# A change to a kernel

A Trainium2 kernel in raw Bass. Each change is traced through the code before it is run; then its result is given, and at the end why.

## The kernel

This version passes the check below. Parts that the changes do not touch are left out, as marked.

~~~python
from contextlib import ExitStack
import concourse.bass as bass
from concourse import mybir
ALU = mybir.AluOpType
ACT = mybir.ActivationFunctionType
AX = mybir.AxisListType
F32 = mybir.dt.float32
F16 = mybir.dt.float16
I16 = mybir.dt.int16
U16 = mybir.dt.uint16
RMAX = bass.bass_isa.ReduceOp.absmax
P = 128
EPS = 1e-5
WS = 16.0
FS = 256.0
MS = 64.0
HD = 16
NH = 16
PAIRS = NH // 2
QMAX = 32767.0
LEVELS = 65536.0
# ... lines 22 to 27 stand in the diff
    xv = x.rearrange("b (p t) d -> b p t d", t=KT)
    cv = ctx.rearrange("b (p t) d -> b p t d", t=KT)
    ov = out.rearrange("b (p t) d -> b p t d", t=KT)
    qk_dram = nc.dram_tensor("qk_dram", (3, 4, 2, HD, 4 * KT * S), F16, kind="Internal").ap()
    rec_dram = nc.dram_tensor("rec_dram", (3, 4, 4 * S), F32, kind="Internal").ap()
    with ExitStack() as es:
        def sb(name, shape, dt):
            return es.enter_context(nc.sbuf_tensor(name, shape, dt))
        def pb(name, shape, dt):
            return es.enter_context(nc.psum_tensor(name, shape, dt))
        def sem(name):
            return es.enter_context(nc.semaphore(name))
        ident = sb("ident", [P, P], F32)
        wf = {n: sb("wf_" + n, [P, 2, D], F32) for n in "qkv"}
        wh = {n: sb("wh_" + n, [P, 2, D], F16) for n in "qkv"}
        wl = {n: sb("wl_" + n, [P, 2, D], F16) for n in "qkv"}
        wof = sb("wof", [P, 4, D], F32)
        woh = sb("woh", [P, 4, D], F16)
# ... lines 46 to 52 stand in the diff
        tg = sb("tg", [P, 1], F32)
        tgs = sb("tgs", [P, 1], F32)
        half = sb("half", [P, KT], F32)
        xt = sb("xt", [P, 3, KT, D], F32)
        ct = sb("ct", [P, KT, D], F32)
        xn = sb("xn", [P, KT, D], F32)
        stats = sb("stats", [P, KT, 6], F32)
        mv = sb("mv", [P, KT, 2], F32)
        ve = sb("ve", [P, KT], F32)
        rstd = sb("rstd", [P, KT], F32)
        xh = sb("xh", [P, 2, S], F16)
        xl = sb("xl", [P, 2, S], F16)
        ch = sb("ch", [P, 2, S], F16)
        cl = sb("cl", [P, 2, S], F16)
        qk = sb("qk", [P, 4, 2, S], F16)
        kst = sb("kst", [97, 3, PAIRS, S], F16)
        qst = sb("qst", [97, 3, 2, PAIRS, S], F16)
        vt = sb("vt", [P, 3, KT, NH, 32], F32)
        negm = sb("negm", [P, 3, KT, NH], F32)
        mrow = sb("mrow", [8, 2, S], F16)
        pt = sb("pt", [P, 2, 2, KT, 2, S], F32)
        ot = sb("ot", [P, 3, 4, S], F32)
        den = sb("den", [P, 32], F32)
        rec = sb("rec", [P, 32], F32)
        recb = sb("recb", [P, 4, S], F32)
        at = sb("at", [P, 4, S], F32)
        ah = sb("ah", [P, 4, S], F16)
        al = sb("al", [P, 4, S], F16)
        xr = sb("xr", [P, KT, D], F32)
        xb = sb("xb", [P, KT, D], F32)
        y = sb("y", [P, KT, D], F32)
        stats2 = sb("stats2", [P, KT, 6], F32)
        mv2 = sb("mv2", [P, KT, 2], F32)
        ve2 = sb("ve2", [P, KT], F32)
        rstd2 = sb("rstd2", [P, KT], F32)
# ... lines 88 to 100 stand in the diff
        weights_split = sem("weights_split")
        gate_done = sem("gate_done")
        gate_scaled = sem("gate_scaled")
        bias_ready = sem("bias_ready")
        x_loaded = sem("x_loaded")
        c_loaded = sem("c_loaded")
        stats_done = sem("stats_done")
        mv_done = sem("mv_done")
        ve_done = sem("ve_done")
        rstd_done = sem("rstd_done")
        xn_ready = sem("xn_ready")
        xt_done = sem("xt_done")
        xh_done = sem("xh_done")
        xl_done = sem("xl_done")
        ct_done = sem("ct_done")
        ch_done = sem("ch_done")
        cl_done = sem("cl_done")
        q_done = sem("q_done")
        qh_done = sem("qh_done")
        ql_done = sem("ql_done")
        k_done = sem("k_done")
        kh_done = sem("kh_done")
        kl_done = sem("kl_done")
# ... lines 124 to 126 left out
        s_done = sem("s_done")
        max_done = sem("max_done")
        mt_done = sem("mt_done")
        mh_done = sem("mh_done")
        ma_loaded = sem("ma_loaded")
        mb_loaded = sem("mb_loaded")
        st_done = sem("st_done")
        exp_done = sem("exp_done")
        v_done = sem("v_done")
        v_taken = sem("v_taken")
        pv_done = sem("pv_done")
        ot_taken = sem("ot_taken")
        den_loaded = sem("den_loaded")
        rec_done = sem("rec_done")
        rec_written = sem("rec_written")
# ... lines 142 to 148 left out
        y_done = sem("y_done")
# ... lines 150 to 153 left out
        rstd2_done = sem("rstd2_done")
        ln_done = sem("ln_done")
        ln_stored = sem("ln_stored")
        lmax_tmp = sem("lmax_tmp")
        lmax_done = sem("lmax_done")
        counts = {e.engine: e.alloc_register("count") for e in (nc.gpsimd, nc.sync, nc.scalar, nc.vector)}
        def count(n):
            return max(n, 0) if isinstance(n, int) else n
        def held(eng, n):
            if isinstance(n, int):
                return max(n, 0)
            eng.reg_mov(counts[eng.engine], n)
            eng.wait_ge(ident_set, 1)
            return counts[eng.engine]
        def upto(it, k):
# ... lines 169 to 174 stand in the diff
                    body(it, it % 3)
            with eng.Fori(FIRST, LAST - 1, 3) as i:
                for d in range(3):
                    body(i + d, (FIRST + d) % 3)
            for it in SPAN:
                if it > LAST:
                    body(it, it % 3)
# ... lines 182 to 200 stand in the diff
                    sp.wait_ge(y_done, held(sp, upto(it, -2)))
                    sp.dma_start(ov[it - 2], y[:]).then_inc(y_stored, 16)
# ... lines 203 to 209 stand in the diff
                if has(it, -1):
                    sp.wait_ge(ot_taken, held(sp, 2 * upto(it, -1)))
                    sp.wait_ge(rec_done, held(sp, upto(it, -2)))
                    sp.dma_start(den[:], ot[HD:P:32, n].rearrange("p u q -> p (u q)")).then_inc(den_loaded, 16)
                if has(it, 0):
                    sp.wait_ge(mh_done, held(sp, 2 * it + 2))
                    for r in range(2):
                        sp.dma_start(qst[96:97, b, r, 4:8, :], mrow[4 * r:4 * r + 4, 1, :]).then_inc(mb_loaded, 16)
                if has(it, -1):
                    sp.wait_ge(rec_done, held(sp, upto(it, -1)))
                    sp.dma_start(rec_dram[n].rearrange("c (g w) -> (c g) w", w=32), rec[:]).then_inc(rec_written, 16)
# ... lines 221 to 227 stand in the diff
                    sp.wait_ge(rec_written, held(sp, 16 * upto(it, -1)))
                    sp.wait_ge(at_done, held(sp, upto(it, -2)))
                    sp.dma_start(recb[:].rearrange("p u q -> p (u q)"),
                                 rec_dram[n].rearrange("c (o w) -> c o w", o=1).broadcast_to((4, 32, 4 * S))
                                 ).then_inc(rec_loaded, 16)
                kd = kst[:, n].rearrange("p j q -> p (j q)")
                qd = [qst[:, n, r].rearrange("p j q -> p (j q)") for r in range(2)]
                if has(it, 2):
                    sp.wait_ge(stack_loaded, held(sp, 128 * upto(it, -1)))
                    for i, (ready, written) in enumerate(((qh_done, q_written), (ql_done, q_written), (kh_done, k_written), (kl_done, k_written))):
# ... lines 238 to 245 stand in the diff
                                     ).then_inc(stack_loaded, 16)
                        sp.dma_start(qd[r][lo + 2 * HD:lo + 3 * HD], qk_dram[n, 1, r]).then_inc(stack_loaded, 16)
                if has(it, 1):
                    sp.wait_ge(mh_done, held(sp, 2 * it + 3))
                    for r in range(2):
                        sp.dma_start(qst[96:97, (b + 1) % 3, r, 0:4, :], mrow[4 * r:4 * r + 4, 0, :]).then_inc(ma_loaded, 16)
                if has(it, 2):
                    sp.wait_ge(k_written, held(sp, 32 * upto(it, 2)))
                    for r in range(2):
                        lo = 48 * r
                        sp.dma_start(kd[lo:lo + 2 * HD], qk_dram[n, 2:4, r]).then_inc(stack_loaded, 16)
                        sp.dma_start(kd[lo + 2 * HD:lo + 3 * HD], qk_dram[n, 2, r]).then_inc(stack_loaded, 16)
            iterations(nc.sync, body)
            sp.wait_ge(y_stored, 16 * NB)
            sp.wait_ge(ln_stored, 16 * NB)
        @block.tensor
        def _(pe):
            def split_product(o, lh, ll, rh, rl, last):
                terms = [(l, r, k) for l, r in ((lh, rh), (lh, rl), (ll, rh)) for k in range(last)]
# ... lines 265 to 288 stand in the diff
                    for c in range(4):
                        mm = nc.tensor.matmul(pv_ps[32 * c:32 * c + 32, u % 2, :],
                                              vt[:, b, kt, 8 * (c // 2) + 2 * u + c % 2, :],
# ... lines 292 to 348 stand in the diff
                    if has(it, 1):
                        n = (b + 1) % 3
                        if j == 0:
                            pe.wait_ge(stack_loaded, 128 * upto(it, 1))
                        for tt in range(KT):
                            pe.wait_ge(max_done, count(16 * (it + 1) + 2 * j + tt - 1))
                            for r in range(2):
                                mm = nc.tensor.matmul(s_ps[tt][:, r, :], qst[0:96, n, r, j, tt * P:(tt + 1) * P],
                                                      kst[0:96, n, j, :], start=True, stop=True)
                            mm.then_inc(s_done, 1)
                    if has(it, 0):
                        if j == 0:
# ... lines 361 to 371 stand in the diff
                        if j == 2:
                            pe.wait_ge(v_taken, count(it + 1))
                        values(it, b, j // 2 - 1)
            iterations(nc.tensor, body)
        @block.scalar
        def _(act):
            act.wait_ge(g_loaded, 16)
            nc.scalar.activation(tg[:], gx[:], ACT.Tanh).then_inc(gate_done, 1)
# ... lines 380 to 386 stand in the diff
                act.wait_ge(pv_done, count(4 * bat + 2 * hf + 2))
                act.wait_ge(at_done, count(bat - 2))
                nc.scalar.copy(ot[:, b, 2 * hf:2 * hf + 2, :], pv_ps[:]).then_inc(ot_taken, 1)
# ... lines 390 to 431 stand in the diff
                        take(it, b, 0)
# ... lines 433 to 533 stand in the diff
            nc.gpsimd.memset(ident[:], 0.0).then_inc(ident_set, 1)
            pool.wait_ge(ident_set, 1)
            nc.gpsimd.affine_select(out=ident[:], in_=ident[:], compare_op=ALU.not_equal, fill=1.0, base=0,
                                    pattern=[[-1, P]], channel_multiplier=1).then_inc(ident_set, 1)
# ... lines 538 to 545 stand in the diff
                nc.gpsimd.tensor_tensor(out_[:], eps_out[:], half[:], ALU.pow).then_inc(second, 1)
            def body(it, b):
                n = (b + 2) % 3
# ... lines 549 to 558 stand in the diff
                                            ALU.add).then_inc(xb_done, 1)
                    pool.wait_ge(rec_loaded, held(pool, 16 * upto(it, -1)))
                    pool.wait_ge(al_done, held(pool, upto(it, -2)))
                    nc.gpsimd.tensor_tensor(at[:], ot[:, n], recb[:], ALU.mult).then_inc(at_done, 1)
# ... lines 563 to 568 stand in the diff
            pool.wait_ge(lmax_tmp, NB + 1)
def feed_forward(nc, t, out):
    NB, S, D = out.shape
    F = t["w_gate"].shape[0]
    KT = S // P
    DT = D // P
    FT = F // P
    CB = 2
    CW = CB * S
    NC = NB // CB
    PR = FT // 2
    NBLK = D // 32
    ov = out.rearrange("b (p t) d -> b p t d", t=KT)
    with ExitStack() as es:
        def sb(name, shape, dt):
            return es.enter_context(nc.sbuf_tensor(name, shape, dt))
        def sem(name):
            return es.enter_context(nc.semaphore(name))
        ident = sb("ident16", [P, P], F16)
        wgt = sb("wgt", [P, 2, DT, F], F16)
        wut = sb("wut", [P, 2, DT, F], F16)
        wdt = sb("wdt", [P, 2, FT, D], F16)
        xq = sb("xq", [P, 2, NC, DT, CW], F16)
        scal = sb("scal", [P, 32], F32)
        gx = sb("gf", [P, 1], F32)
        cmax = sb("cmax", [P, 4, NC * PR], F32)
        vmax = sb("vmax", [P, 4, 2], F32)
        ps = es.enter_context(nc.psum_tensor("pairs", [P, 4, 2, CW], F32))
# ... lines 597 to 639 left out
        def held(eng, n):
            if isinstance(n, int):
                return n
            eng.reg_mov(counts[eng.engine], n)
            eng.wait_ge(id_set, 1)
            return counts[eng.engine]
# ... lines 646 to 648 left out
        with ExitStack() as ws:
            def wb(name, shape, dt):
                return ws.enter_context(nc.sbuf_tensor(name, shape, dt))
# ... lines 652 to 762 left out
        with ExitStack() as ws:
            def wb(name, shape, dt):
                return ws.enter_context(nc.sbuf_tensor(name, shape, dt))
# ... lines 766 to 778 left out
                def project(w, done, free):
                    def body(c, d):
                        for p in range(PR):
                            pe.wait_ge(free, PR * c + p + 1)
                            for k in range(2):
                                f = 2 * p + k
                                terms = [(a, b, dt) for a, b in ((0, 0), (0, 1), (1, 0)) for dt in range(DT)]
                                for n, (a, b, dt) in enumerate(terms):
                                    mm = nc.tensor.matmul(ps[:, p, k, :], w[:, a, dt, f * P:(f + 1) * P],
                                                          xq[:, b, c, dt, :], start=n == 0, stop=n == len(terms) - 1)
                            mm.then_inc(done, 1)
                    rounds(nc.tensor, body)
# ... lines 791 to 847 left out
            def _(dve):
# ... lines 849 to 874 left out
                def gate(c, d):
                    for p in range(PR):
                        dve.wait_ge(u_done, PR * c + p + 1)
                        nc.vector.tensor_reduce(cmax[:, 1, bass.ds(PR * c + p, 1)], ps[:, p], AX.XY, ALU.max,
                                                apply_absolute_value=True).then_inc(u_max, 1)
                    dve.wait_ge(sq_done, c + 1)
                    nc.vector.tensor_tensor(gb[:, c], ia[:, d], ib[:, d].bitcast(U16), ALU.mult).then_inc(p2_done, 1)
                    dve.wait_ge(p2_done, c + 1 + 2)
                    nc.vector.tensor_reduce(cmax[:, 2, bass.ds(c, 1)], gb[:, c], AX.XY, ALU.max,
                                            apply_absolute_value=True).then_inc(p2_max, 1)
# ... lines 885 to 890 left out
                scale(vmax[:, 1, 1:2], col(SX), 1.0 / FS, SU, KU)
                dve.wait_ge(all_max, 3)
                scale(vmax[:, 2, 1:2], col(SG), 1.0 / LEVELS, S2, K2)
                def products(c, d):
                    dve.wait_ge(qu_done, PR * c + PR + PR)
                    dve.wait_ge(q2_done, c + 1)
                    nc.vector.tensor_tensor(gb[:, c], ia[:, d], ib[:, d], ALU.mult).then_inc(p3_done, 1)
                    dve.wait_ge(p3_done, c + 1 + 2)
                    nc.vector.tensor_reduce(cmax[:, 3, bass.ds(c, 1)], gb[:, c], AX.XY, ALU.max,
                                            apply_absolute_value=True).then_inc(p3_max, 1)
# ... lines 901 to 904 left out
                nc.vector.tensor_tensor(col(KD), col(S2), col(SU), ALU.mult).then_inc(p3_max, 1)
                dve.wait_ge(p3_max, NC + 1)
                scale(vmax[:, 3, 1:2], col(KD), 1.0, S3, K3)
                dve.wait_ge(gf_tanh, 1)
                linked(nc.vector.tensor_scalar(col(KD), col(S3), col(TG), 1.0 / FS, ALU.mult, ALU.mult))
                def last(c, d):
# ... lines 911 to 914 left out
                    nc.vector.tensor_tensor(ia[:, d].bitcast(F16), ib[:, d], h3[:, d], ALU.subtract).then_inc(l3_done, 1)
                    for b in range(CB):
                        dve.wait_ge(y_loaded[d], 8 * (c - d) + 16)
                        dve.wait_ge(d_done, CB * c + b + 1 + 2 * CB)
                        nc.vector.scalar_tensor_tensor(out=yb[:, d, b, :], in0=ps[:, 3, b, :], scalar=col(KD),
                                                       in1=yb[:, d, b, :], op0=ALU.mult, op1=ALU.add).then_inc(z_done, 1)
                rounds(nc.vector, last)
            @block.gpsimd
            def _(pool):
                for i in range(4):
                    pool.wait_ge(g_max, held(pool, NC + 1 + i))
                    nc.gpsimd.partition_all_reduce(vmax[:, i, 1:2], vmax[:, i, 0:1], P, RMAX).then_inc(all_max, 1)
                def body(c, d):
                    pool.wait_ge(z_stored[d], held(pool, 8 * CB * (c - d) + 16))
# ... lines 929 to 932 left out
            def _(sp):
                def body(c, d):
                    for b in range(CB):
                        sp.wait_ge(z_done, held(sp, CB * c + b + 1 + CB))
# ... lines 937 to 941 left out
                for d in range(2):
                    sp.wait_ge(z_stored[d], held(sp, 16 * NB // 2 + 16))
def build(nc, a, out):
    NB, S, D = out.shape
    with ExitStack() as es:
        a["lnall"] = es.enter_context(nc.sbuf_tensor("lnall", [P, NB, S // P * D], F32))
        a["lnmax"] = es.enter_context(nc.sbuf_tensor("lnmax", [P, 1], F32))
# ... lines 949 to 951 left out
def kernel(x, ctx_1024, g_xattn, g_ffn, L0_xattn_Wq, L0_xattn_bq, L0_xattn_Wk, L0_xattn_bk, L0_xattn_Wv, L0_xattn_bv,
           L0_xattn_Wo, L0_xattn_bo, L0_ffn_w_gate, L0_ffn_w_up, L0_ffn_w_down):
    import numpy as np
    import concourse.bacc as bacc
    from concourse.bass_utils import run_bass_kernel_spmd
    def columns(v):
        return np.asarray(v).reshape(-1, P).T
    arrays = {
# ... lines 960 to 966 stand in the diff
    feed, aps = {}, {}
    for name, a in arrays.items():
        a = np.ascontiguousarray(a)
# ... lines 970 to 975 left out
~~~

## The check

Each version is built for the chip and then run in the instruction-level simulator with its race detector on. The run must end, and the outputs must be finite and agree with the reference within bounds. A version can fail by a data race, a semaphore race, a deadlock, NaN or inf, wrong values, a read of memory that it has not written, or a refusal by the build. The simulator fills memory that was never written with NaN and refuses most reads of bytes that still belong to an earlier tile. The race detector takes semaphore waits and drains, with what follows from them, as order. Queue order serves between TensorE's matmuls and transposes, except in the row-tile case below; on another engine it does not order a compute instruction's write after an earlier compute instruction's read, whatever the distance. It also counts as data races, when nothing orders them, two engines on one PSUM bank and 32-partition quadrant, reads included; two matmuls from different row tiles of one tiling mode into one bank and quadrant; and two Pool instructions in which different Q7 cores both read or both write the same 16 partitions, the cores being counted from each operand's start partition. A wait on an engine's compute instruction covers its earlier compute instructions. Most reads of SBUF or PSUM bytes last written under another tensor's name are refused, padding included.

## Change 1, to the kernel above

~~~diff
--- before.py
+++ after.py
@@ -22,6 +22,7 @@
 def attention(nc, t, x, ctx, out):
     NB, S, D = x.shape
     KT = S // P
+    UNITS = PAIRS * KT
     SPAN = range(-3, NB + 2)
     FIRST = 4
     LAST = FIRST + 3 * ((NB - 3 - FIRST) // 3) - 1
@@ -46,7 +47,8 @@
         wol = sb("wol", [P, 4, D], F16)
         bqk = sb("bqk", [P, 2, 2], F32)
         bqk_s = sb("bqk_s", [P, 2, 2], F32)
-        bv = sb("bv", [P, D], F32)
+        bvc = sb("bvc", [P, 4], F32)
+        bvw = sb("bvw", [P, 4, P], F32)
         bo = sb("bo", [P, D], F32)
         tbo = sb("tbo", [P, D], F32)
         gx = sb("gx", [P, 1], F32)
@@ -88,13 +90,15 @@
         ln = sb("ln", [P, KT, D], F32)
         lmax = sb("lmax", [P, 1], F32)
         s_ps = [pb(f"s_ps{i}", [P, 2, S], F32) for i in range(2)]
-        st_ps = [pb(f"st_ps{i}", [P, KT, 2, S], F32) for i in range(2)]
+        st_ps = [pb(f"st_ps{i}", [P, 2, S], F32) for i in range(3)]
         pv_ps = pb("pv_ps", [P, 2, S], F32)
-        misc = pb("misc", [P, 2, S], F32)
+        misc = [pb(f"misc{i}", [P, 2, S], F32) for i in range(2)]
         ident_set = sem("ident_set")
         consts_set = sem("consts_set")
         w_loaded = sem("w_loaded")
         wo_loaded = sem("wo_loaded")
+        bv_spread = sem("bv_spread")
+        bvo_done = sem("bvo_done")
         b_loaded = sem("b_loaded")
         g_loaded = sem("g_loaded")
         wo_zeroed = sem("wo_zeroed")
@@ -169,6 +173,8 @@
             return min(max(it + k + 1, 0), NB) if isinstance(it, int) else it + (k + 1)
         def has(it, k):
             return not isinstance(it, int) or 0 <= it + k < NB
+        def first(it, at):
+            return isinstance(it, int) and it == at
         def iterations(eng, body):
             for it in SPAN:
                 if it < FIRST:
@@ -182,19 +188,20 @@
         block = es.enter_context(nc.Block())
         @block.sync
         def _(sp):
+            sp.dma_start(xt[:, 0], xv[0]).then_inc(x_loaded, 16)
             for n in "qkv":
                 sp.dma_start(wf[n][:], t["w" + n].rearrange("(t p) e -> p t e", p=P)).then_inc(w_loaded, 16)
+            sp.dma_start(ct[:], cv[0]).then_inc(c_loaded, 16)
+            sp.dma_start(gx[:], t["gx"].rearrange("(o d) -> o d", o=1).broadcast_to((P, 1))).then_inc(g_loaded, 16)
             sp.dma_start(bqk[:, 0, :], t["bq"]).then_inc(b_loaded, 16)
             sp.dma_start(bqk[:, 1, :], t["bk"]).then_inc(b_loaded, 16)
-            sp.dma_start(bv[:], t["bv"].rearrange("(o d) -> o d", o=1).broadcast_to((P, D))).then_inc(b_loaded, 16)
             sp.dma_start(bo[:], t["bo"].rearrange("(o d) -> o d", o=1).broadcast_to((P, D))).then_inc(b_loaded, 16)
-            sp.dma_start(gx[:], t["gx"].rearrange("(o d) -> o d", o=1).broadcast_to((P, 1))).then_inc(g_loaded, 16)
-            sp.wait_ge(wo_zeroed, 1)
+            sp.wait_ge(wo_zeroed, 2)
             for c in range(4):
                 h0 = 8 * (c // 2) + c % 2
                 src = t["wo"].rearrange("(h j) n -> j h n", j=HD)[:, h0:h0 + 7:2, :]
                 sp.dma_start(wof[32 * c:32 * c + HD, :, :], src).then_inc(wo_loaded, 16)
-            sp.wait_ge(consts_set, 4)
+                sp.dma_start(bvc[32 * c:32 * c + HD, :], t["bv"][c * HD:(c + 1) * HD, :]).then_inc(wo_loaded, 16)
             def body(it, b):
                 n = (b + 2) % 3
                 if has(it, -2):
@@ -203,7 +210,7 @@
                 if has(it, -1):
                     sp.wait_ge(xb_done, held(sp, upto(it, -2)))
                     sp.dma_start(xr[:], xv[it - 1]).then_inc(xr_loaded, 16)
-                if has(it, 3):
+                if has(it, 3) and not first(it, -3):
                     sp.wait_ge(xn_ready, held(sp, upto(it, 0)))
                     sp.wait_ge(x_loaded, held(sp, 16 * upto(it, 2)))
                     sp.dma_start(xt[:, b], xv[it + 3]).then_inc(x_loaded, 16)
@@ -221,7 +228,7 @@
                 if has(it, -2):
                     sp.wait_ge(ln_done, held(sp, KT * upto(it, -2)))
                     sp.dma_start(t["lnall"][:, it - 2, :], ln[:].rearrange("p t d -> p (t d)")).then_inc(ln_stored, 16)
-                if has(it, 3):
+                if has(it, 3) and not first(it, -3):
                     sp.wait_ge(ct_done, held(sp, upto(it, 2)))
                     sp.dma_start(ct[:], cv[it + 3]).then_inc(c_loaded, 16)
                 if has(it, -1):
@@ -238,8 +245,10 @@
                         sp.wait_ge(ready, held(sp, upto(it, 2)))
                         sp.dma_start(qk_dram[n, i].rearrange("r j (a c) -> a (r j) c", a=4),
                                      qk[:, i].rearrange("p t q -> p (t q)")).then_inc(written, 16)
-                    sp.wait_ge(st_done, held(sp, PAIRS * upto(it, -1)))
+                    sp.wait_ge(st_done, held(sp, UNITS * upto(it, -1)))
                     sp.wait_ge(q_written, held(sp, 32 * upto(it, 2)))
+                    if first(it, -2):
+                        sp.wait_ge(consts_set, 6)
                     for r in range(2):
                         lo = 48 * r
                         sp.dma_start(qd[r][lo:lo + 2 * HD], qk_dram[n, 0:1, r].broadcast_to((2, HD, 4 * KT * S))
@@ -265,24 +274,24 @@
                 for n, (l, r, k) in enumerate(terms):
                     mm = nc.tensor.matmul(o, l(k), r(k), start=n == 0, stop=n == len(terms) - 1)
                 return mm
-            def project(nm, xh_, xl_, done):
+            def project(bank, nm, xh_, xl_, done):
                 for e in range(2):
-                    mm = split_product(misc[:, e, :], lambda k: wh[nm][:, k, e * P:(e + 1) * P],
+                    mm = split_product(bank[:, e, :], lambda k: wh[nm][:, k, e * P:(e + 1) * P],
                                        lambda k: wl[nm][:, k, e * P:(e + 1) * P],
                                        lambda k: xh_[:, k, :], lambda k: xl_[:, k, :], 2)
                 mm.then_inc(done, 1)
-            def turn(src, done):
+            def turn(bank, src, done):
                 for d in range(2):
                     for tt in range(KT):
-                        mm = nc.tensor.transpose(misc[:, d, tt * P:(tt + 1) * P], src[:, tt, d * P:(d + 1) * P], ident[:])
+                        mm = nc.tensor.transpose(bank[:, d, tt * P:(tt + 1) * P], src[:, tt, d * P:(d + 1) * P], ident[:])
                 mm.then_inc(done, 1)
-            def turn_max(b, hf):
+            def turn_max(bank, b, hf):
                 for tt in range(KT):
-                    mm = nc.tensor.transpose(misc[0:8, 0, tt * P:(tt + 1) * P],
+                    mm = nc.tensor.transpose(bank[0:8, 0, tt * P:(tt + 1) * P],
                                              negm[:, b, tt, 8 * hf:8 * hf + 8], ident[:])
                 mm.then_inc(mt_done, 1)
             def values(bat, b, u):
-                pe.wait_ge(exp_done, count(PAIRS * bat + 2 * u + 2))
+                pe.wait_ge(exp_done, count(UNITS * bat + 2 * KT * (u + 1)))
                 if u % 2 == 0:
                     pe.wait_ge(ot_taken, count(2 * bat + u // 2))
                 for kt in range(KT):
@@ -292,57 +301,57 @@
                                               pt[:, u % 2, c // 2, kt, c % 2, :],
                                               start=kt == 0, stop=kt == KT - 1)
                 mm.then_inc(pv_done, 1)
+            pe.wait_ge(bv_spread, 1)
+            pe.wait_ge(wo_loaded, 128)
+            for u in range(4):
+                mm = nc.tensor.matmul(misc[1][:, 0, :], bvw[:, u, :], wof[:, u, :], start=u == 0, stop=u == 3)
+            mm.then_inc(bvo_done, 1)
             pe.wait_ge(ident_set, 2)
             pe.wait_ge(weights_split, 8)
-            pe.wait_ge(consts_set, 4)
+            pe.wait_ge(gate_scaled, 3)
             def body(it, b):
                 for j in range(PAIRS):
+                    bank = misc[j % 2]
                     if j == 0 and has(it, 2):
                         pe.wait_ge(v_taken, upto(it, 1))
-                        pe.wait_ge(y_done, upto(it, -2))
                         pe.wait_ge(xn_ready, upto(it, 2))
-                        turn(xn, xt_done)
+                        turn(bank, xn, xt_done)
                     if j == 1 and has(it, 0):
                         pe.wait_ge(y_done, upto(it, -2))
-                        pe.wait_ge(xl_done, upto(it, 2))
                         pe.wait_ge(max_done, 16 * upto(it, 0))
-                        turn_max(b, 1)
+                        turn_max(bank, b, 1)
                     if j == 2 and has(it, 2):
                         pe.wait_ge(xl_done, upto(it, 2))
+                        pe.wait_ge(c_loaded, 16 * upto(it, 2))
+                        turn(bank, ct, ct_done)
+                    if j == 3 and has(it, 2):
                         pe.wait_ge(mh_done, 2 * upto(it, 0))
-                        pe.wait_ge(c_loaded, 16 * upto(it, 2))
-                        turn(ct, ct_done)
-                    if j == 3 and has(it, 2):
+                        pe.wait_ge(xl_done, upto(it, 2))
+                        project(bank, "q", xh, xl, q_done)
+                    if j == 4 and has(it, 2):
                         pe.wait_ge(cl_done, upto(it, 2))
-                        project("q", xh, xl, q_done)
-                    if j == 4 and has(it, 2):
+                        project(bank, "k", ch, cl, k_done)
+                    if j == 5 and has(it, 1):
                         pe.wait_ge(ql_done, upto(it, 2))
                         pe.wait_ge(qh_done, upto(it, 2))
-                        project("k", ch, cl, k_done)
-                    if j == 5 and has(it, 1):
-                        pe.wait_ge(kl_done, upto(it, 2))
-                        pe.wait_ge(kh_done, upto(it, 2))
                         pe.wait_ge(mh_done, 2 * upto(it, 0))
                         pe.wait_ge(max_done, count(16 * (it + 1) + 8))
-                        turn_max((b + 1) % 3, 0)
+                        turn_max(bank, (b + 1) % 3, 0)
                     if j == 6 and has(it, 2):
                         pe.wait_ge(kl_done, upto(it, 2))
                         pe.wait_ge(kh_done, upto(it, 2))
-                        if has(it, 1):
-                            pe.wait_ge(mh_done, count(2 * it + 3))
                         for tt in range(KT):
-                            mm = split_product(misc[:, tt, :], lambda k: ch[:, k, tt * P:(tt + 1) * P],
+                            mm = split_product(bank[:, tt, :], lambda k: ch[:, k, tt * P:(tt + 1) * P],
                                                lambda k: cl[:, k, tt * P:(tt + 1) * P],
                                                lambda k: wh["v"][:, k, :], lambda k: wl["v"][:, k, :], 2)
                         mm.then_inc(v_done, 1)
                     if j == 7 and has(it, -1):
-                        pe.wait_ge(v_taken, upto(it, 2))
-                        pe.wait_ge(mh_done, 2 * upto(it, 0))
+                        pe.wait_ge(mh_done, count(2 * it + 3) if has(it, 1) else 2 * NB)
                         pe.wait_ge(y_done, upto(it, -2))
                         pe.wait_ge(al_done, upto(it, -1))
                         pe.wait_ge(ah_done, upto(it, -1))
                         for tt in range(KT):
-                            mm = split_product(misc[:, tt, :], lambda k: ah[:, k, tt * P:(tt + 1) * P],
+                            mm = split_product(bank[:, tt, :], lambda k: ah[:, k, tt * P:(tt + 1) * P],
                                                lambda k: al[:, k, tt * P:(tt + 1) * P],
                                                lambda k: woh[:, k, :], lambda k: wol[:, k, :], 4)
                         mm.then_inc(o_done, 1)
@@ -361,11 +370,11 @@
                             pe.wait_ge(ma_loaded, count(32 * it + 32))
                         if j == 4:
                             pe.wait_ge(mb_loaded, count(32 * it + 32))
-                        pe.wait_ge(exp_done, count(PAIRS * it + j - 1))
                         for kt in range(KT):
-                            mm = nc.tensor.matmul(st_ps[j % 2][:, kt], kst[:, b, j, kt * P:(kt + 1) * P],
-                                                  qst[:, b, :, j, :], start=True, stop=True)
-                        mm.then_inc(st_done, 1)
+                            u = KT * j + kt
+                            pe.wait_ge(exp_done, count(UNITS * it + u - 2))
+                            nc.tensor.matmul(st_ps[(b + u) % 3][:], kst[:, b, j, kt * P:(kt + 1) * P],
+                                             qst[:, b, :, j, :], start=True, stop=True).then_inc(st_done, 1)
                     if j == 0 and has(it, -1):
                         values(it - 1, (b + 2) % 3, 3)
                     if j in (2, 4, 6) and has(it, 0):
@@ -380,7 +389,7 @@
             act.wait_ge(w_loaded, 48)
             for n in "qkv":
                 nc.scalar.activation(wh[n][:], wf[n][:], ACT.Copy, scale=WS).then_inc(weights_split, 1)
-            act.wait_ge(wo_loaded, 64)
+            act.wait_ge(wo_loaded, 128)
             nc.scalar.activation(woh[:], wof[:], ACT.Copy, scale=WS).then_inc(weights_split, 1)
             act.wait_ge(bias_ready, 1)
             def take(bat, b, hf):
@@ -390,42 +399,49 @@
             def max_row(bat, hf):
                 act.wait_ge(mt_done, count(2 * bat + hf + 1))
                 act.wait_ge((ma_loaded, mb_loaded)[hf], count(32 * bat))
-                nc.scalar.activation(mrow[:, hf, :], misc[0:8, 0, :], ACT.Copy, scale=1.0 / MS).then_inc(mh_done, 1)
-            def high(i, done):
+                nc.scalar.activation(mrow[:, hf, :], misc[1][0:8, 0, :], ACT.Copy, scale=1.0 / MS).then_inc(mh_done, 1)
+            def high(i, bank, done):
                 for e in range(2):
-                    op = nc.scalar.activation(qk[:, 2 * i, e, :], misc[:, e, :], ACT.Identity, bias=bqk_s[:, i, e:e + 1])
+                    op = nc.scalar.activation(qk[:, 2 * i, e, :], bank[:, e, :], ACT.Identity, bias=bqk_s[:, i, e:e + 1])
                 op.then_inc(done, 1)
             def body(it, b):
                 for j in range(PAIRS):
                     if j == 0 and has(it, 2):
                         act.wait_ge(xt_done, upto(it, 2))
                         act.wait_ge(q_done, upto(it, 1))
-                        nc.scalar.copy(xh[:], misc[:]).then_inc(xh_done, 1)
+                        nc.scalar.copy(xh[:], misc[0][:]).then_inc(xh_done, 1)
                     if j == 1 and has(it, 0):
                         max_row(it, 1)
                     if j == 2 and has(it, 2):
                         act.wait_ge(ct_done, upto(it, 2))
                         act.wait_ge(v_done, upto(it, 1))
-                        nc.scalar.copy(ch[:], misc[:]).then_inc(ch_done, 1)
+                        nc.scalar.copy(ch[:], misc[0][:]).then_inc(ch_done, 1)
                     if j == 3 and has(it, 2):
                         act.wait_ge(q_done, upto(it, 2))
                         act.wait_ge(q_written, 32 * upto(it, 1))
-                        high(0, qh_done)
+                        high(0, misc[1], qh_done)
                     if j == 4 and has(it, 2):
                         act.wait_ge(k_done, upto(it, 2))
                         act.wait_ge(k_written, 32 * upto(it, 1))
-                        high(1, kh_done)
+                        high(1, misc[0], kh_done)
                     if j == 5 and has(it, 1):
                         max_row(it + 1, 0)
                     if j == 6 and has(it, -1):
                         act.wait_ge(at_done, upto(it, -1))
                         act.wait_ge(o_done, upto(it, -2))
                         nc.scalar.copy(ah[:], at[:]).then_inc(ah_done, 1)
+                    if j == 7 and has(it, 2):
+                        act.wait_ge(v_done, upto(it, 2))
+                        act.wait_ge(pv_done, 4 * upto(it, -1))
+                        nc.scalar.activation(vt[:, (b + 2) % 3, :, :, 0:HD], misc[0][:].rearrange("p t (h j) -> p t h j", j=HD),
+                                             ACT.Copy, scale=1.0 / WS).then_inc(v_taken, 1)
                     if has(it, 0):
-                        act.wait_ge(st_done, count(PAIRS * it + j + 1))
                         act.wait_ge(pv_done, count(4 * it + j // 2 - 1))
-                        nc.scalar.activation(pt[:, (j // 2) % 2, j % 2], st_ps[j % 2][:], ACT.Exp,
-                                             scale=1.0 / (WS * WS * HD ** 0.5)).then_inc(exp_done, 1)
+                        for kt in range(KT):
+                            u = KT * j + kt
+                            act.wait_ge(st_done, count(UNITS * it + u + 1))
+                            nc.scalar.activation(pt[:, (j // 2) % 2, j % 2, kt], st_ps[(b + u) % 3][:], ACT.Exp,
+                                                 scale=1.0 / (WS * WS * HD ** 0.5)).then_inc(exp_done, 1)
                     if j == 0 and has(it, -1):
                         take(it - 1, (b + 2) % 3, 1)
                     if j == 4 and has(it, 0):
@@ -433,101 +449,94 @@
             iterations(nc.scalar, body)
         @block.vector
         def _(dve):
+            def normal_stats(it, b):
+                for tt in range(KT):
+                    nc.vector.bn_stats(stats[:, tt, :], xt[:, b, tt, :]).then_inc(stats_done, 1)
+                dve.wait_ge(xn_ready, upto(it, 2))
+                dve.wait_ge(stats_done, held(dve, KT * upto(it, 3)))
+                for tt in range(KT):
+                    nc.vector.bn_aggr(mv[:, tt, :], stats[:, tt, :]).then_inc(mv_done, 1)
             nc.vector.memset(half[:], -0.5).then_inc(consts_set, 1)
+            nc.vector.memset(wof[:], 0.0).then_inc(wo_zeroed, 1)
+            nc.vector.memset(bvc[:], 0.0).then_inc(wo_zeroed, 1)
             nc.vector.memset(lmax[:], 0.0).then_inc(lmax_done, 1)
-            nc.vector.memset(wof[:], 0.0).then_inc(wo_zeroed, 1)
-            nc.vector.memset(qst[:], 0.0).then_inc(consts_set, 1)
             nc.vector.memset(kst[96:97], MS).then_inc(consts_set, 1)
-            dve.wait_ge(b_loaded, 64)
+            dve.wait_ge(x_loaded, 16)
+            normal_stats(-3, 0)
+            dve.wait_ge(weights_split, 3)
+            for n in "qkv":
+                nc.vector.scalar_tensor_tensor(out=wl[n][:], in0=wf[n][:], scalar=WS, in1=wh[n][:], op0=ALU.mult,
+                                               op1=ALU.subtract).then_inc(weights_split, 1)
+            dve.wait_ge(wo_loaded, 128)
+            nc.vector.tensor_copy(bvw[:], bvc[:].rearrange("p (u o) -> p u o", o=1).broadcast_to((P, 4, P))).then_inc(bv_spread, 1)
+            dve.wait_ge(weights_split, 7)
+            nc.vector.scalar_tensor_tensor(out=wol[:], in0=wof[:], scalar=WS, in1=woh[:], op0=ALU.mult,
+                                           op1=ALU.subtract).then_inc(weights_split, 1)
+            dve.wait_ge(b_loaded, 48)
             nc.vector.tensor_scalar(bqk_s[:], bqk[:], WS, None, ALU.mult).then_inc(bias_ready, 1)
             dve.wait_ge(gate_done, 1)
             nc.vector.tensor_scalar(tgs[:], tg[:], 1.0 / WS, None, ALU.mult).then_inc(gate_scaled, 1)
-            nc.vector.tensor_scalar(tbo[:], bo[:], tg[:, 0:1], None, ALU.mult).then_inc(gate_scaled, 1)
-            dve.wait_ge(weights_split, 4)
-            for n in "qkv":
-                nc.vector.scalar_tensor_tensor(out=wl[n][:], in0=wf[n][:], scalar=WS, in1=wh[n][:], op0=ALU.mult,
-                                               op1=ALU.subtract).then_inc(weights_split, 1)
-            nc.vector.scalar_tensor_tensor(out=wol[:], in0=wof[:], scalar=WS, in1=woh[:], op0=ALU.mult,
-                                           op1=ALU.subtract).then_inc(weights_split, 1)
+            dve.wait_ge(bvo_done, 1)
+            nc.vector.tensor_tensor(tbo[:], misc[1][:, 0, :], bo[:], ALU.add).then_inc(gate_scaled, 1)
             dve.wait_ge(gate_scaled, 2)
-            dve.wait_ge(consts_set, 4)
-            def low(i, done):
+            nc.vector.tensor_scalar(tbo[:], tbo[:], tg[:, 0:1], None, ALU.mult).then_inc(gate_scaled, 1)
+            dve.wait_ge(bias_ready, 1)
+            def low(i, bank, done):
                 for e in range(2):
-                    op = nc.vector.scalar_tensor_tensor(out=qk[:, 2 * i + 1, e, :], in0=misc[:, e, :],
+                    op = nc.vector.scalar_tensor_tensor(out=qk[:, 2 * i + 1, e, :], in0=bank[:, e, :],
                                                         scalar=bqk_s[:, i, e:e + 1], in1=qk[:, 2 * i, e, :],
                                                         op0=ALU.add, op1=ALU.subtract)
                 op.then_inc(done, 1)
             def body(it, b):
+                def row_maxima(j, tt):
+                    if has(it, 1):
+                        dve.wait_ge(s_done, count(16 * (it + 1) + 2 * j + tt + 1))
+                        lo = 8 * (j // 4) + j % 4
+                        nc.vector.tensor_reduce(negm[:, (b + 1) % 3, tt, lo:lo + 5:4], s_ps[tt][:], AX.X, ALU.max,
+                                                negate=True).then_inc(max_done, 1)
                 for j in range(PAIRS):
                     if j == 0 and has(it, 2):
                         dve.wait_ge(xh_done, upto(it, 2))
-                        nc.vector.tensor_tensor(xl[:], misc[:], xh[:], ALU.subtract).then_inc(xl_done, 1)
-                    if j == 1 and has(it, 3):
-                        dve.wait_ge(x_loaded, 16 * upto(it, 3))
-                        for tt in range(KT):
-                            nc.vector.bn_stats(stats[:, tt, :], xt[:, b, tt, :]).then_inc(stats_done, 1)
-                        dve.wait_ge(stats_done, held(dve, KT * upto(it, 3)))
-                        for tt in range(KT):
-                            nc.vector.bn_aggr(mv[:, tt, :], stats[:, tt, :]).then_inc(mv_done, 1)
-                    if j == 1 and has(it, -2):
-                        dve.wait_ge(rstd2_done, upto(it, -2))
-                        dve.wait_ge(ln_stored, 16 * upto(it, -3))
-                        for tt in range(KT):
-                            nc.vector.tensor_scalar(ln[:, tt, :], y[:, tt, :], mv2[:, tt, 0:1], rstd2[:, tt:tt + 1],
-                                                    ALU.subtract, ALU.mult).then_inc(ln_done, 1)
-                        dve.wait_ge(ln_done, KT * upto(it, -2))
-                        nc.vector.tensor_reduce(t["lnmax"][:], ln[:], AX.XY, ALU.max,
-                                                apply_absolute_value=True).then_inc(lmax_tmp, 1)
-                        dve.wait_ge(lmax_tmp, upto(it, -2))
-                        dve.wait_ge(lmax_done, upto(it, -2))
-                        nc.vector.tensor_tensor(lmax[:], lmax[:], t["lnmax"][:], ALU.max).then_inc(lmax_done, 1)
-                    if j == 2 and has(it, -1):
-                        dve.wait_ge(den_loaded, 16 * upto(it, -1))
-                        dve.wait_ge(rec_written, 16 * upto(it, -2))
-                        nc.vector.reciprocal(rec[:], den[:]).then_inc(rec_done, 1)
+                        nc.vector.tensor_tensor(xl[:], misc[0][:], xh[:], ALU.subtract).then_inc(xl_done, 1)
                     if j == 2 and has(it, 2):
                         dve.wait_ge(ch_done, upto(it, 2))
-                        nc.vector.tensor_tensor(cl[:], misc[:], ch[:], ALU.subtract).then_inc(cl_done, 1)
+                        nc.vector.tensor_tensor(cl[:], misc[0][:], ch[:], ALU.subtract).then_inc(cl_done, 1)
                     if j == 3 and has(it, 2):
                         dve.wait_ge(qh_done, upto(it, 2))
-                        low(0, ql_done)
+                        low(0, misc[1], ql_done)
                     if j == 4 and has(it, 2):
                         dve.wait_ge(kh_done, upto(it, 2))
-                        low(1, kl_done)
-                    if j == 4 and has(it, 3):
-                        dve.wait_ge(rstd_done, upto(it, 3))
-                        dve.wait_ge(xt_done, upto(it, 2))
-                        for tt in range(KT):
-                            op = nc.vector.tensor_scalar(xn[:, tt, :], xt[:, b, tt, :], mv[:, tt, 0:1],
-                                                         rstd[:, tt:tt + 1], ALU.subtract, ALU.mult)
-                        op.then_inc(xn_ready, 1)
-                    if j == 6 and has(it, 2):
-                        dve.wait_ge(v_done, upto(it, 2))
-                        dve.wait_ge(pv_done, 4 * upto(it, -1))
-                        for tt in range(KT):
-                            op = nc.vector.scalar_tensor_tensor(
-                                out=vt[:, (b + 2) % 3, tt, :, 0:HD], in0=misc[:, tt, :].rearrange("p (h j) -> p h j", j=HD),
-                                scalar=1.0 / WS, in1=bv[:].rearrange("p (h j) -> p h j", j=HD), op0=ALU.mult, op1=ALU.add)
-                        op.then_inc(v_taken, 1)
+                        low(1, misc[0], kl_done)
                     if j == 7 and has(it, -1):
                         dve.wait_ge(o_done, upto(it, -1))
                         dve.wait_ge(xb_done, upto(it, -1))
                         dve.wait_ge(y_stored, 16 * upto(it, -2))
                         dve.wait_ge(ln_done, KT * upto(it, -2))
-                        nc.vector.scalar_tensor_tensor(out=y[:], in0=misc[:], scalar=tgs[:, 0:1], in1=xb[:],
+                        nc.vector.scalar_tensor_tensor(out=y[:], in0=misc[1][:], scalar=tgs[:, 0:1], in1=xb[:],
                                                        op0=ALU.mult, op1=ALU.add).then_inc(y_done, 1)
+                    row_maxima(j, 0)
+                    if j == 1 and has(it, -1):
+                        dve.wait_ge(den_loaded, 16 * upto(it, -1))
+                        dve.wait_ge(rec_written, 16 * upto(it, -2))
+                        nc.vector.reciprocal(rec[:], den[:]).then_inc(rec_done, 1)
+                    if j == 5 and has(it, 3) and not first(it, -3):
+                        dve.wait_ge(x_loaded, 16 * upto(it, 3))
+                        normal_stats(it, b)
+                    if j == 6 and has(it, -2):
+                        dve.wait_ge(ln_done, KT * upto(it, -2))
+                        dve.wait_ge(lmax_done, upto(it, -2))
+                        nc.vector.tensor_reduce(t["lnmax"][:], ln[:], AX.XY, ALU.max,
+                                                apply_absolute_value=True).then_inc(lmax_tmp, 1)
+                        dve.wait_ge(lmax_tmp, upto(it, -2))
+                        nc.vector.tensor_tensor(lmax[:], lmax[:], t["lnmax"][:], ALU.max).then_inc(lmax_done, 1)
+                    row_maxima(j, 1)
+                    if j == 7 and has(it, -1):
                         dve.wait_ge(y_done, upto(it, -1))
                         for tt in range(KT):
                             nc.vector.bn_stats(stats2[:, tt, :], y[:, tt, :]).then_inc(stats2_done, 1)
                         dve.wait_ge(stats2_done, held(dve, KT * upto(it, -1)))
                         for tt in range(KT):
                             nc.vector.bn_aggr(mv2[:, tt, :], stats2[:, tt, :]).then_inc(mv2_done, 1)
-                    if has(it, 1):
-                        for tt in range(KT):
-                            dve.wait_ge(s_done, count(16 * (it + 1) + 2 * j + tt + 1))
-                            lo = 8 * (j // 4) + j % 4
-                            nc.vector.tensor_reduce(negm[:, (b + 1) % 3, tt, lo:lo + 5:4], s_ps[tt][:], AX.X, ALU.max,
-                                                    negate=True).then_inc(max_done, 1)
             iterations(nc.vector, body)
         @block.gpsimd
         def _(pool):
@@ -538,8 +547,7 @@
             nc.gpsimd.memset(vt[:, :, :, :, HD:32], 0.0).then_inc(ident_set, 1)
             pool.wait_ge(ident_set, 3)
             nc.gpsimd.memset(vt[:, :, :, :, HD:HD + 1], 1.0).then_inc(consts_set, 1)
-            pool.wait_ge(consts_set, 4)
-            pool.wait_ge(gate_scaled, 2)
+            pool.wait_ge(consts_set, 3)
             def root(var, eps_out, out_, first, second, batches):
                 nc.gpsimd.tensor_scalar(eps_out[:], var, EPS, 1.0, ALU.add, ALU.mult).then_inc(first, 1)
                 pool.wait_ge(first, held(pool, batches))
@@ -549,10 +557,15 @@
                 if has(it, -2):
                     pool.wait_ge(mv2_done, held(pool, KT * upto(it, -2)))
                     root(mv2[:, :, 1], ve2, rstd2, ve2_done, rstd2_done, upto(it, -2))
-                if has(it, 3):
-                    pool.wait_ge(mv_done, held(pool, KT * upto(it, 3)))
-                    root(mv[:, :, 1], ve, rstd, ve_done, rstd_done, upto(it, 3))
+                    pool.wait_ge(rstd2_done, held(pool, upto(it, -2)))
+                    pool.wait_ge(lmax_tmp, held(pool, upto(it, -3)))
+                    pool.wait_ge(ln_stored, held(pool, 16 * upto(it, -3)))
+                    for tt in range(KT):
+                        nc.gpsimd.tensor_scalar(ln[:, tt, :], y[:, tt, :], mv2[:, tt, 0:1], rstd2[:, tt:tt + 1],
+                                                ALU.subtract, ALU.mult).then_inc(ln_done, 1)
                 if has(it, -1):
+                    if first(it, 1):
+                        pool.wait_ge(gate_scaled, 3)
                     pool.wait_ge(xr_loaded, held(pool, 16 * upto(it, -1)))
                     pool.wait_ge(y_done, held(pool, upto(it, -2)))
                     nc.gpsimd.tensor_tensor(xb[:], xr[:], tbo[:].rearrange("p (o d) -> p o d", o=1).broadcast_to((P, KT, D)),
@@ -563,6 +576,18 @@
                     pool.wait_ge(ah_done, held(pool, upto(it, -1)))
                     pool.wait_ge(o_done, held(pool, upto(it, -2)))
                     nc.gpsimd.tensor_tensor(al[:], at[:], ah[:], ALU.subtract).then_inc(al_done, 1)
+                if has(it, 3):
+                    pool.wait_ge(mv_done, held(pool, KT * upto(it, 3)))
+                    root(mv[:, :, 1], ve, rstd, ve_done, rstd_done, upto(it, 3))
+                    pool.wait_ge(rstd_done, held(pool, upto(it, 3)))
+                    pool.wait_ge(xt_done, held(pool, upto(it, 2)))
+                    for tt in range(KT):
+                        op = nc.gpsimd.tensor_scalar(xn[:, tt, :], xt[:, b, tt, :], mv[:, tt, 0:1],
+                                                     rstd[:, tt:tt + 1], ALU.subtract, ALU.mult)
+                    op.then_inc(xn_ready, 1)
+                if first(it, -3):
+                    for n in range(3):
+                        nc.gpsimd.memset(qst[:, n], 0.0).then_inc(consts_set, 1)
             iterations(nc.gpsimd, body)
             pool.wait_ge(lmax_done, NB + 1)
             nc.gpsimd.partition_all_reduce(t["lmaxall"][:], lmax[:], P, RMAX).then_inc(lmax_tmp, 1)
@@ -960,7 +985,7 @@
         "x": x, "ctx": ctx_1024, "gx": g_xattn, "gf": g_ffn,
         "wq": np.asarray(L0_xattn_Wq).T, "wk": np.asarray(L0_xattn_Wk).T, "wv": np.asarray(L0_xattn_Wv).T,
         "wo": np.asarray(L0_xattn_Wo).T, "bq": columns(L0_xattn_bq), "bk": columns(L0_xattn_bk),
-        "bv": L0_xattn_bv, "bo": L0_xattn_bo,
+        "bv": np.asarray(L0_xattn_bv).reshape(2, 4, 2, HD).transpose(0, 2, 3, 1).reshape(4 * HD, 4), "bo": L0_xattn_bo,
         "w_gate": L0_ffn_w_gate, "w_up": L0_ffn_w_up, "w_down": L0_ffn_w_down,
     }
     nc = bacc.Bacc("TRN2", target_bir_lowering=False, num_devices=1)
~~~

### Trace

1. Diff hunks in order.
- `UNITS = PAIRS * KT`; `bv` replaced by `bvc` [P,4] and `bvw` [P,4,P].
- `st_ps` becomes three one-bank tiles, `misc` two; new semaphores `bv_spread`, `bvo_done`; helper `first`.
- SP: batch 0 of `xt`/`ct` loaded up front, `bvc` loads, `wo_zeroed` 2, `consts_set` 6 at it=-2, `st_done` in units.
- PE: start product `bvw`·`wof` into `misc[1]`; jobs alternate on `misc[j % 2]`; scores per unit in `st_ps[(b + u) % 3]`.
- ACT: exp per unit; the `vt` copy arrives at j=7.
- DVE: start reordered, `tbo` built from PSUM, stats at j=5, reciprocal at j=1, `ln` and `xn` gone.
- Pool: takes `ln`, `xn` and the `qst` memsets.
- Host: `bv` becomes (64,4).

2. Space. S = D = 256 and KT = 2, so [P,2,S] F32 is 2 KiB, one bank. PSUM is 2+3+1+2 = 8 banks, exactly the eight the Trainium skill's PSUM page gives. SBUF grows by about 1 KiB (2 KiB `bvw` less 1 KiB `bv`); NB is not printed, so no total is formed.

3. Is the folded bias right? Host row c*16+j, column u holds head 8*(c//2)+2u+c%2. `wof[32*c:...]` takes heads from `h0 = 8 * (c // 2) + c % 2` in steps of 2: the same heads. Summing over u gives bv·Wo on every output row. Normalised weights sum to one, so adding it after the projection is equivalent; `tbo` = tg·(bvWo+bo), while `tgs` removes WS from the rest. Rows 16 to 31 of each group are zero in both operands, through `wo_zeroed` 2, then SP, then `wo_loaded` 128 (8 DMAs).

4. Start semaphores. `weights_split`: the DVE wait for 3 can only be met by ACT's first three, since DVE's own follow it; 7 needs ACT's four and DVE's three; 8 is all. `gate_scaled` counts `tgs`, add, multiply; the in-place multiply waits for 2, PE for 3 before touching `misc[1]` again. `consts_set`: `half`, `kst` and the `vt` ones make 3 before Pool goes on; three `qst` memsets make 6. `b_loaded` 48 is three DMAs. Cycle? DVE waits `bvo_done`; PE needs only `bv_spread`, issued earlier by DVE, and `wo_loaded`. No cycle.

5. PE lost its `consts_set` wait. Who orders `qst`, `kst[96]` and the ones of `vt`? SP takes `sp.wait_ge(consts_set, 6)` at it=-2 before the first stack DMA, and PE waits `stack_loaded` 128 before its first read. Ordered transitively.

6. `misc[0]`, users j=0,2,4,6. j=0 waits `v_taken`, the ACT read of the j=6 result; j=2 `xl_done`, behind `xh_done`; j=4 `cl_done`; j=6 `kl_done` and `kh_done`. ACT and DVE reads of this bank are chained by `xh_done`, `ch_done`, `kh_done`. No two engines meet.

7. `misc[1]`, users j=1,3,5,7. Middle trip: j=1 waits `y_done`; j=3 waits `mh_done` 2(it+1); j=5 `ql_done`, `qh_done`; j=7 `mh_done` 2it+3. Early trips are suspicious: at it=0, j=1 follows j=5 of it=-1 (no j=7 there), with `y_done` 0. What orders ACT's `max_row(0, 0)`? j=0 of it=0 waits `v_taken` 2, issued by ACT at j=7 of it=-1 after that read. For it=1, `v_taken` 3 likewise. At it=-1, j=3 follows the q of it=-2; `xl_done` 2 comes later on DVE than that `low`. At it=NB-2, j=3 is absent and j=5 still has `mh_done` 2*upto(it,0). At it=NB-1, j=7 waits 2*NB; at it=NB, `y_done` NB-1. Every gap is covered.

8. `st_ps`. Global unit g = 16it+u; 16 ≡ 1 mod 3, so (b+u)%3 equals g%3, including in the Fori, where b is (4+d)%3. Unit g reuses g-3's bank and needs `exp_done` ≥ g-2: exactly the wait. ACT waits g+1. `values` waits 16bat+4(u+1), the last unit of j=2u+1. `pt` reuse: group j//2-2 done is `pv_done` 4it+j//2-1. Counts agree.

9. `vt` on ACT: slot (b+2)%3 held batch it-1; `pv_done` 4*it covers PE's reads, and `values` waits `v_taken` it+1. Four-dimensional views match: [P,2,16,16]. The Pool memset of columns 16 to 31 precedes through `xn_ready`.

10. Pool `xn`. Reads `xt`: `mv_done` implies DVE's `x_loaded`. Writes `xn`: `xt_done` upto(it,2). Pool queue order does not protect a write after a read, so who orders the next `pow` into `rstd` after the `xn` read? `mv_done` of the next batch follows DVE's `dve.wait_ge(xn_ready, upto(it, 2))`. `ve` is covered by the `rstd_done` wait, `stats` and `mv` by that same `xn_ready`. SP overwrites `xt[:, b]` after `xn_ready` it+1. Closed.

11. Pool `ln`. Overwriting waits `lmax_tmp` and `ln_stored`, both for batch it-3. `y`, `mv2` and `rstd2` of batch it-2 are rewritten only after DVE's `ln_done` KT*(it-1) at j=7. `ve2` falls under `rstd2_done`. `lnmax`: `lmax_done` it-1 counts the memset plus it-2 maxima. Last trip NB+1: `lmax_tmp` NB-1, then the tail `lmax_done` NB+1. Fine. Pool operands are all SBUF starting at partition 0, with fp32 [P,1] scalars.

12. Deadlock search across trip it. DVE j=1 waits `den_loaded`, from SP, from ACT's take at j=0, from PE's `values` at j=0: no later dependence. SP waits `ct_done` (PE j=2, needing DVE j=0), then loads `recb`; Pool makes `at`; ACT j=6 `ah`; Pool `al`; PE j=7. PE at j=7 needs exp unit 12, ACT j=6. DVE j=5 needs SP's x load, whose waits are old, and `xn` from Pool's previous trip. DVE j=6 needs `ln`, first in Pool's trip. At it=-2, SP's `consts_set` 6 needs only Pool's it=-3, fed by DVE's start. No cycle.

13. Removed waits: the DVE and Pool `gate_scaled` waits are replaced by Pool's `first(it, 1)` before the first `tbo` read. `x_loaded` and `c_loaded` totals hold because it=-3 skips its loads. `root`'s parameter `first` shadows only inside `root`.

14. Weighing: no fault found. The riskiest access is the it=0 j=1 write of `misc[1]` after ACT's read, closed by `pe.wait_ge(v_taken, upto(it, 1))`; next the `rstd` rewrite, closed by `dve.wait_ge(xn_ready, upto(it, 2))`. Residual risk lies in left-out lines. The forecast is a pass.

Verdict before the run: it passes the check (chance of passing: 85 in 100).

### Result

The version passed the check.

## Why change 1 passed

A near version failed with a semaphore race:

~~~text
SemaphoreRace: Activation (I-3106) waits for semaphore $103 wo_loaded >= 64, which can be met by SP (I-62) (incremented it to 16), SP (I-63) (incremented it to 32), SP (I-64) (incremented it to 48), SP (I-65) (incremented it to 64) and also by SP (I-66) (incremented it to 80), SP (I-67) (incremented it to 96), SP (I-68) (incremented it to 112), SP (I-69) (incremented it to 128): on hardware the wait may pass after either.
~~~

From that version to this one:

~~~diff
--- before.py
+++ after.py
@@ -390,5 +390,5 @@
             for n in "qkv":
                 nc.scalar.activation(wh[n][:], wf[n][:], ACT.Copy, scale=WS).then_inc(weights_split, 1)
-            act.wait_ge(wo_loaded, 64)
+            act.wait_ge(wo_loaded, 128)
             nc.scalar.activation(woh[:], wof[:], ACT.Copy, scale=WS).then_inc(weights_split, 1)
             act.wait_ge(bias_ready, 1)
~~~

The weakest place is ACT's read of `wof` for `woh`. The loop `for c in range(4):` now issues two DMAs per trip on `wo_loaded`, one into `wof` and one into `bvc`: eight increments of 16, 128 in all. `act.wait_ge(wo_loaded, 128)` equals that total, so only all eight completions can meet it. DVE and PE also wait for 128.

The near version differs in that ACT line alone, which kept 64. Its message names the Activation wait `wo_loaded >= 64` and lists I-62 to I-65 and also I-66 to I-69. Those are the eight loads; any mix of them can bring the count to 64 while a `wof` load is unfinished. In the kernel before the change only the four `wof` loads incremented the semaphore, so 64 was the full total.

The rule comes from the message; the Trainium skill's DMA page supports it, since DMAs in flight that share one semaphore can fill each other's count. On a chip, `woh` could then be formed from rows still zero or partly landed (not run).

The other reuse, `misc[1]` at `it` = 0, is held by `pe.wait_ge(v_taken, upto(it, 1))`, which needs `v_taken` 2, issued by ACT after its `max_row` read.

The trace in hindsight. The forecast was right. Step 3 came nearest: it counted "`wo_loaded` 128 (8 DMAs)", but only for the zeroed rows; no step tested ACT's own wait, the near version's one fault.

Step 10 is false in "`stats` and `mv` by that same `xn_ready`". In `normal_stats` the `bn_stats` writes stand before `dve.wait_ge(xn_ready, upto(it, 2))`, so that wait protects `mv`, not `stats`. `stats` is protected by DVE's earlier `dve.wait_ge(xh_done, upto(it, 2))` at j=0, which follows the previous batch's `mv_done` through `xn_ready` and `xt_done`.

Step 13 is false in "the DVE and Pool `gate_scaled` waits are replaced": DVE's `dve.wait_ge(gate_scaled, 2)` remains, and only Pool's moved.

Step 14 leaves a doubt over left-out lines; the pass settles it for the checker.

To carry over. When a change adds DMAs to a semaphore that already has waiters, recount the total and check every engine's wait on it: a wait below the new total can be met by the added transfers, unless they are ordered after the wait or after the increments that it counts.
